# A change to a kernel

A Trainium2 kernel in raw Bass. Each change is traced through the code before it is run; then its result is given, and at the end why.

## The inputs

From the reference program:

~~~python
kernel_name = 'mk_early_fusion_embed_d1_tok_img768_r4_24fd2d'
~~~

The reference program's inputs, by name, type and shape:

~~~text
x: float32 [64, 3, 84, 84]
x_txt: int32 [64, 32]
L0_tok_w0: float32 [12, 3, 3, 3]
L0_tok_s0: float32 [12]
L0_tok_b0: float32 [12]
L0_tok_wdw: float32 [588, 1, 3, 3]
L0_tok_sdw: float32 [588]
L0_tok_bdw: float32 [588]
L0_tok_wpw: float32 [588, 12, 1, 1]
L0_tok_spw: float32 [588]
L0_tok_bpw: float32 [588]
L0_tok_w1: float32 [48, 12, 4, 4]
L0_tok_s1: float32 [48]
L0_tok_b1: float32 [48]
L0_tok_w2: float32 [48, 48, 2, 2]
L0_tok_s2: float32 [48]
L0_tok_b2: float32 [48]
L0_tok_w3: float32 [192, 48, 2, 2]
L0_tok_s3: float32 [192]
L0_tok_b3: float32 [192]
L0_txt_embedding: float32 [50257, 192]
L0_txt_pos_encoding: float32 [1, 512, 192]
L0_txt_ln_g: float32 [4, 192]
L0_txt_ln_b: float32 [4, 192]
L0_txt_in_w: float32 [4, 576, 192]
L0_txt_conv_w: float32 [4, 288, 1, 3]
L0_txt_dt_w: float32 [4, 288, 288]
L0_txt_dt_b: float32 [4, 288]
L0_txt_out_w: float32 [4, 192, 288]
L0_txt_layer_scale: float32 [4, 192]
L0_txt_final_g: float32 [192]
L0_txt_final_b: float32 [192]
L0_attn_W_qkv: float32 [192, 4608]
L0_attn_b_qkv: float32 [4608]
L0_attn_W_proj: float32 [1536, 192]
L0_attn_b_proj: float32 [192]
L0_ffn_Wr: float32 [8, 192]
L0_ffn_Wi: float32 [8, 768, 192]
L0_ffn_bi: float32 [8, 768]
L0_ffn_Wo: float32 [8, 192, 768]
L0_ffn_bo: float32 [8, 192]
~~~

## The kernel

This version passes the check below. Parts that the changes do not touch are left out, as marked.

~~~python
from contextlib import ExitStack
import concourse.bass as bass
from concourse import mybir
F32 = mybir.dt.float32
F32R = mybir.dt.float32r
BF16 = mybir.dt.bfloat16
I32 = mybir.dt.int32
U32 = mybir.dt.uint32
ALU = mybir.AluOpType
ACT = mybir.ActivationFunctionType
AX_X = mybir.AxisListType.X
BATCH = 64
D = 192
HALF = D // 2
TEXT_LEN = 32
IMG_LEN = 25
SEQ = IMG_LEN + TEXT_LEN
TOKENS = BATCH * SEQ
EPS = 1e-5
# ... lines 20 to 26 stand in the diff
    T = TEXT_LEN
    seqs_per_tile = 128 // T
    tiles = BATCH * T // 128
    TG = 4
# ... lines 31 to 37 stand in the diff
        def ps(name, shape):
            return ctx.enter_context(nc.psum_tensor("txt_ps_" + name, shape, F32))
        def sem(name):
            return ctx.enter_context(nc.semaphore("txt_" + name))
        idx = sb("idx", [128, tiles], I32)
        pos = sb("pos", [128, D])
        x = sb("x", [128, tiles, D])
# ... lines 45 to 82 stand in the diff
        scale_halved = sem("scale_halved")
        out_w_ready = sem("out_w_ready")
        stats_done = sem("stats_done")
        var_ready = sem("var_ready")
        eps_added = sem("eps_added")
        rstd_ready = sem("rstd_ready")
        normed = sem("normed")
# ... lines 90 to 95 stand in the diff
        x2_sg_done = sem("x2_sg_done")
        ssm_ready = sem("ssm_ready")
        dt_done = sem("dt_done")
        dt_sg_done = sem("dt_sg_done")
        gate_done = sem("gate_done")
        xg_ready = sem("xg_ready")
# ... lines 102 to 106 left out
        def over_steps(eng, body):
            for g in range(groups):
                body(g, 0, g)
            with eng.Fori(1, LAYERS - 1) as layer:
                for g in range(groups):
# ... lines 112 to 117 stand in the diff
        @block.sync
        def _(sp):
            sp.dma_start(idx[:], io["txt_idx"]).then_inc(idx_loaded, 16)
            for dst, name in ((pos, "txt_pos"), (ident, "ident"), (final_g, "txt_final_g"), (final_b, "txt_final_b"),
                              (ln_gb, "txt_ln_gb"), (taps, "txt_taps"), (dt_b, "txt_dt_b")):
# ... lines 123 to 129 stand in the diff
                    sp.wait_ge(out_w_ready, layer)
# ... lines 131 to 137 stand in the diff
            with sp.Fori(1, LAYERS) as layer:
                load_layer(layer)
            rows = io["h"].rearrange("(n b t) d -> b t n d", b=seqs_per_tile, t=SEQ)
            for g in range(groups):
                sp.wait_ge(final_ready, g + 1)
                for b in range(seqs_per_tile):
                    sp.dma_start(rows[b, IMG_LEN:SEQ, g * TG:(g + 1) * TG, :],
                                 x[b * T:(b + 1) * T, g * TG:(g + 1) * TG, :]).then_inc(h_stored, 16)
            sp.wait_ge(h_stored, 16 * groups * seqs_per_tile)
        @block.gpsimd
        def _(pool):
            def gather(g):
                for t in range(g * TG, (g + 1) * TG):
                    pool.indirect_dma_start(
                        out=x[:, t, :], out_offset=None, in_=io["embedding"],
                        in_offset=bass.IndirectOffsetOnAxis(ap=idx[:, t:t + 1].bitcast(U32), axis=0),
                    ).then_inc(gathered[g], 16)
# ... lines 155 to 163 stand in the diff
                pool.tensor_scalar(var_eps[:], mv[:, par, :, 1], EPS, None, ALU.add).then_inc(eps_added, 1)
                pool.wait_ge(eps_added, n + 1)
                pool.tensor_tensor(rstd[:, par, :], var_eps[:], minus_half[:], ALU.pow).then_inc(rstd_ready, 1)
# ... lines 167 to 177 stand in the diff
            gather(1)
            scale_out_weights(0)
            gather(2)
            gather(3)
            def step(i, layer, g):
                if not (isinstance(i, int) and i == steps - 1):
                    inverse_deviation(i + 1, (g + 1) % 2)
                if g == 1 and reached(layer, 1):
                    scale_out_weights(layer)
            over_steps(pool, step)
            for g in range(groups):
# ... lines 189 to 302 stand in the diff
                for t in range(TG):
                    s = dve.bn_stats(stats[:, t, :], x[:, g * TG + t, :])
                s.then_inc(stats_done, 1)
                dve.wait_ge(stats_done, n + 1)
                dve.sem_inc(wait_carrier, 1)
                for t in range(TG):
                    s = dve.bn_aggr(mv[:, par, t, :], stats[:, t, :])
                s.then_inc(var_ready, 1)
            def normalise(n, g, par):
                dve.wait_ge(rstd_ready, n + 1)
# ... lines 313 to 350 stand in the diff
                                  ALU.add).then_inc(added, 1)
            dve.wait_ge(const_loaded, 16 * 7)
            def embed(g):
                dve.wait_ge(gathered[g], 16 * TG)
                for t in range(g * TG, (g + 1) * TG):
                    dve.tensor_tensor(x[:, t, :], x[:, t, :], pos[:], ALU.add).then_inc(embedded, 1)
                dve.wait_ge(embedded, (g + 1) * TG)
            embed(0)
            statistics(0, 0, 0)
            normalise(0, 0, 0)
            def step(i, layer, g):
                more = not (isinstance(i, int) and i == steps - 1)
                if more:
                    if reached(i, 3):
                        dve.wait_ge(added, i - 2)
# ... lines 366 to 374 stand in the diff
                if reached(i, 1):
                    apply_gate(i - 1, (g - 1) % groups)
            def final_norm(g):
                dve.wait_ge(added, steps - groups + 1 + g)
                statistics(steps + g, g, g % 2)
                dve.wait_ge(rstd_ready, steps + g + 1)
                if g == 0:
                    dve.wait_ge(turned, 2 * steps)
                else:
                    dve.wait_ge(final_ready, g)
                for t in range(TG):
                    s = dve.scalar_tensor_tensor(xn[:, t, :], x[:, g * TG + t, :], mv[:, g % 2, t, 0:1], final_g[:],
                                                 ALU.subtract, ALU.mult)
                s.then_inc(scaled, 1)
                dve.wait_ge(scaled, g + 1)
                for t in range(TG):
                    s = dve.scalar_tensor_tensor(x[:, g * TG + t, :], xn[:, t, :], rstd[:, g % 2, t:t + 1], final_b[:],
                                                 ALU.mult, ALU.add)
# ... lines 393 to 403 left out
ROW = D + 2
SLOT = 128
# ... lines 406 to 408 left out
RING = 4
PAIR = 2 * SEQ
HEADS = 8
TILES = TOKENS // PAIR
SCALING = float(D) ** 0.5
def attention_stage(nc, io, slots, wait_carrier):
    GB = 4
    GT = GB * SEQ
    groups = BATCH // GB
# ... lines 418 to 424 left out
    PART = 4
    PARTS = ALL_BLOCKS // PART
    QK_PARTS = BLOCKS // PART
    PIECE = PART * 128
    PIECES = PARTS - QK_PARTS
    BIG, SMALL = 128, D - 128
    PIECES_AT = ((0,), (1, 2), (3,), (4, 5))
    with ExitStack() as ctx:
        def sb(name, shape, dt=F32):
            return ctx.enter_context(nc.sbuf_tensor("att_sb_" + name, shape, dt))
        def ps(name, shape):
            return ctx.enter_context(nc.psum_tensor("att_ps_" + name, shape, F32))
        def sem(name):
            return ctx.enter_context(nc.semaphore("att_" + name))
        ident = sb("ident", [128, 128])
# ... lines 440 to 448 left out
        mv = sb("mv", [PAIR, 2, 2])
        var_eps = sb("var_eps", [PAIR, 2])
        rstd = sb("rstd", [PAIR, 2])
# ... lines 452 to 455 left out
        xn = sb("xn", [PAIR, 2, 2 * BIG])
# ... lines 457 to 472 left out
        earlier = sb("earlier", [PAIR, 2, PAIR])
# ... lines 474 to 480 left out
        rows = sb("rows", [PAIR, RING, 2, ROW])
# ... lines 482 to 491 left out
        before = sb("before", [PAIR, 2, EXPERTS])
# ... lines 493 to 510 left out
        ring_ps = ps("ring_ps", [128, 2, 512])
# ... lines 512 to 514 left out
        out_ps = ps("out_ps", [BIG, 2, 512])
# ... lines 516 to 552 left out
        v_stored = [sem("v_stored_%d" % i) for i in range(PIECES)]
# ... lines 554 to 605 left out
        def _(sp):
            def store(group, par):
                sp.wait_ge(h1_ready, group * 2 + 2)
                sp.sem_inc(wait_carrier, 1)
                sp.dma_start(io["out"][bass.ds(group * GT, GT), :].rearrange("(t p) d -> p t d", p=PAIR), h1[:, par]
                             ).then_inc(h1_stored[par], 16)
            def load(group, par):
                if reached(group, 2):
                    sp.wait_ge(h_biased, group - 1)
                    sp.wait_ge(normed, group - 1)
                    sp.sem_inc(wait_carrier, 1)
                sp.dma_start(h_in[:, par], io["h"][bass.ds(group * GT, GT), :].rearrange("(t p) d -> p t d", p=PAIR)
                             ).then_inc(h_loaded[par], 16)
            def store_values(group, pieces):
                for piece in pieces:
                    t, part = divmod(piece, PIECES)
                    sp.wait_ge(v_read, group * 2 * PIECES + (piece + 1))
                    sp.sem_inc(wait_carrier, 1)
                    sp.dma_start(io["v"][bass.ds(group * GT + t * PAIR, PAIR), part * PIECE:(part + 1) * PIECE],
                                 v_tok[:, part, :]).then_inc(v_stored[part], 16)
            def load_values(group, j):
                b = group * GB + j
                for part in range(PIECES):
                    sp.wait_ge(v_stored[part], (group * 2 + (j // 2 + 1)) * 16)
                    sp.sem_inc(wait_carrier, 1)
# ... lines 631 to 685 left out
        def _(pool):
# ... lines 687 to 697 left out
            def add_bias(group, par, k):
# ... lines 699 to 702 left out
                for t in range(2):
                    last = pool.tensor_tensor(h1[:, par, t, :], h_in[:, par, t, :], proj_b[:], ALU.add)
# ... lines 705 to 761 left out
            def turn(group, par):
                pe.wait_ge(normed, group + 1)
                slot = ring_slot(group, par, 0)
                for h in range(2):
                    for t in range(2):
                        last = pe.transpose(slot[:, h * GT + t * PAIR:h * GT + (t + 1) * PAIR],
                                            xn[:, t, h * BIG:(h + 1) * BIG], ident[0:PAIR, 0:PAIR])
                last.then_inc(ring_done, 1)
# ... lines 770 to 1269 left out
REG = IMG // GRID
C0, C1, C2 = 3, 12, 48
SETS = 10
PER_SET = 5
UNITS = 4
UI = 8
IN_ROWS = PER_SET * C0 * 3
LANES = PER_SET * C1
XI = REG * (REG + 2)
PE_UNIT = UNITS - 1
ONES_ROW = (1.0, 16.0)
def image_stage(nc, io, wait_carrier):
# ... lines 1282 to 1284 left out
    RPX = REG * REG
    PIX = UI * RPX
    TAPS, SPOTS = 16, 9
# ... lines 1288 to 1290 left out
    RUN = BI * SPOTS
    P_DW, P_SDW, P_BDW, P_BPW, P_LEN = 0, 9, 10, 11, 12
# ... lines 1293 to 1297 left out
    STRIP = OUT_X * BATCH // 4
# ... lines 1299 to 1331 left out
    for use in (("conv1", LAST - 1, 0), ("conv1", LAST - 1, 1), ("conv2", LATE), ("conv1", LAST, 0), ("conv3", LATE),
                ("conv1", LAST, 1), ("conv2", LATE + 1), ("conv3", LATE + 1)):
        enter_ring(*use)
    with ExitStack() as ctx:
        def sb(name, shape, dt=F32):
            return ctx.enter_context(nc.sbuf_tensor("img_sb_" + name, shape, dt))
        def ps(name, shape):
            return ctx.enter_context(nc.psum_tensor("img_ps_" + name, shape, F32))
        def sem(name):
            return ctx.enter_context(nc.semaphore("img_" + name))
# ... lines 1342 to 1349 left out
        par = sb("par", [128, SETS, P_LEN])
# ... lines 1351 to 1357 left out
        taps = sb("taps", [128, 2, TAPS, RUN])
# ... lines 1359 to 1614 left out
        def _(act):
# ... lines 1616 to 1629 left out
            def take_depthwise(s, j):
# ... lines 1631 to 1634 left out
                act.activation(y1_pe[:, j].rearrange("p (b n) -> p b n", b=2), ring[:, k % 2, :, 0:2 * RPX], ACT.Gelu,
                               scale=par[:, s, P_SDW:P_SDW + 1], bias=par[:, s, P_BDW:P_BDW + 1]).then_inc(ring_emptied, 1)
            def make_taps(s, i):
# ... lines 1638 to 1641 left out
                for dy in range(4):
                    dst = taps[:, b, 4 * dy:4 * dy + 4, at:at + UI * SPOTS].rearrange("p d (b g v e) -> p b d g v e", b=4, v=3, e=3)
                    src = y2[:].rearrange("p b (d n) -> p b d n", d=4)[:, :, :, 0:2 * REG * 3].rearrange(
                        "p b d (g v w e) -> p w b d g v e", v=3, w=4, e=3)[:, dy]
                    last = act.activation(dst, src, ACT.Gelu, bias=par[:, s, P_BPW:P_BPW + 1])
                last.then_inc(taps_ready, 1)
            def take_conv1(s, b):
                k = ring_at["conv1", s, b]
                act.wait_ge(ring_filled, k + 1)
                for bank in range(2):
                    src = ring[:, k % 2, bank, 0:PER_SET * UI * SPOTS].rearrange("p (f y x) -> p f y x", y=3, x=3 * PER_SET)
                    at = b * BI + bank * UI
                    for ry in range(GRID):
# ... lines 1655 to 1660 left out
                        last = act.activation(dst, src[:, :, 0:ny, from_x:from_x + nx], ACT.Gelu,
                                              scale=sb1[:, 0:1], bias=sb1[:, 1:2])
                last.then_inc(ring_emptied, 1)
            def take_conv2(k):
                act.wait_ge(ring_filled, ring_at["conv2", k] + 1)
                for a in range(2):
                    src = ring[:, ring_at["conv2", k] % 2, a, 0:4 * STRIP].rearrange("p (d n e) -> p d n e", d=2, e=2)
                    dst = z2[:, :, a * STRIP:(a + 1) * STRIP].rearrange("p (d e) n -> p d n e", d=2)
                    last = act.activation(dst, src, ACT.Gelu, scale=sb2[:, 0:1], bias=sb2[:, 1:2])
# ... lines 1670 to 1723 left out
        def _(dve):
# ... lines 1725 to 1728 left out
            for s in range(SETS):
# ... lines 1730 to 1733 left out
                dve.tensor_scalar(total, window(s, *ORDER[0]), tap(s, *ORDER[0]), None, ALU.mult).then_inc(dw_tap, 1)
# ... lines 1735 to 1738 left out
def expert_stage(nc, io, slots, wait_carrier):
# ... lines 1740 to 1743 left out
    HB = FB // 2
    with ExitStack() as ctx:
        def sb(name, shape, dt=F32):
            return ctx.enter_context(nc.sbuf_tensor("moe_sb_" + name, shape, dt))
        def ps(name, shape):
            return ctx.enter_context(nc.psum_tensor("moe_ps_" + name, shape, F32))
        def sem(name):
            return ctx.enter_context(nc.semaphore("moe_" + name))
        ident = sb("ident", [128, 128])
# ... lines 1753 to 1767 left out
        turned = sem("turned")
# ... lines 1769 to 1785 left out
        def _(sp):
            sp.dma_start(ident[:], io["ident"]).then_inc(ident_loaded, 16)
            def load_rows(s, i):
                row = sp.value_load(slots[0:1, 0, bass.ds(s, 1)], min_val=0, max_val=SPARE)
                if reached(s, AHEAD):
                    sp.wait_ge(added, (s - (AHEAD - 1)) * 16)
                    sp.sem_inc(wait_carrier, 1)
# ... lines 1793 to 1797 left out
            def load_up(s, par):
                expert, changed = weights_of(s)
                if reached(s, 2):
                    sp.wait_ge(up_done, (s - 1) * 2)
                    sp.sem_inc(wait_carrier, 1)
                    sp.wait_ge(hidden_ready, (s - 1) * FB)
                    sp.sem_inc(wait_carrier, 1)
# ... lines 1805 to 1809 left out
            def load_down(s, par):
                expert, changed = weights_of(s)
                if reached(s, 2):
                    sp.wait_ge(bias_added, s - 1)
                    sp.sem_inc(wait_carrier, 1)
# ... lines 1815 to 1834 left out
        def _(pool):
            def add(s, i, k):
                pool.wait_ge(result_ready, s + 1)
                pool.sem_inc(wait_carrier, 1)
                if reached(s, 1):
                    pool.wait_ge(added, s * 16)
                    pool.sem_inc(wait_carrier, 1)
                pool.indirect_dma_start(io["out"], bass.IndirectOffsetOnAxis(x[:, i, D:D + 1].bitcast(U32), 0),
                                        result[:, i % 2, :], None, compute_op=ALU.add).then_inc(added, 16)
# ... lines 1844 to 1846 left out
        def _(pe):
            def turn(s, i, k):
                pe.wait_ge(rows_loaded[i], (k + 1) * 16)
                if reached(s, 2):
                    pe.wait_ge(xT_ready, s - 1)
                for h in range(2):
                    last = pe.transpose(turned_ps[:, i % 2, h * SLOT:(h + 1) * SLOT],
                                        x[:, i, h * HALF:(h + 1) * HALF], ident[:])
                last.then_inc(turned, 1)
            def up(s, i, k):
                pe.wait_ge(up_loaded[i % 2], use_of_pair(i, k) * 32)
                pe.wait_ge(xT_ready, s + 1)
                for b in range(2):
                    if reached(s, 2):
                        pe.wait_ge(hidden_ready, (s - 2) * FB + (b + 1) * HB)
                    for m in range(b * HB, (b + 1) * HB):
                        for h in range(2):
                            mm = pe.matmul(up_ps[:, (i % 2) * 2 + b, (m - b * HB) * SLOT:(m - b * HB + 1) * SLOT],
                                           up_w[:, i % 2, h, m * 128:(m + 1) * 128], xT[:, i % 2, h, :],
                                           start=(h == 0), stop=(h == 1))
                    mm.then_inc(up_done, 1)
            def down_of(s, i, k):
# ... lines 1869 to 1872 left out
                for m in range(FB):
                    mm = pe.matmul(down_ps[:, i % 2, 0:D], hidden[:, i % 2, m, :],
                                   down[:, i % 2, m * D:(m + 1) * D], start=(m == 0), stop=(m == FB - 1))
                mm.then_inc(down_done, 1)
# ... lines 1877 to 1897 left out
        def _(act):
            def gelu(s, i, k):
# ... lines 1900 to 1902 left out
                for m in range(FB):
                    if m % HB == 0:
                        act.wait_ge(up_done, s * 2 + (m // HB + 1))
                    act.activation(hidden[:, i % 2, m, :],
                                   up_ps[:, (i % 2) * 2 + m // HB, (m % HB) * SLOT:(m % HB + 1) * SLOT], ACT.Gelu,
                                   bias=up_b[:, i % 2, m:m + 1]).then_inc(hidden_ready, 1)
            over_slots(act, gelu)
        @block.vector
        def _(dve):
            def take_turned(s, i, k):
                dve.wait_ge(turned, s + 1)
# ... lines 1914 to 1917 left out
            def weigh(s, i, k):
# ... lines 1919 to 1922 left out
                dve.tensor_tensor(biased[:, i % 2], down_ps[:, i % 2, 0:D], down[:, i % 2, FB * D:(FB + 1) * D],
                                  ALU.add).then_inc(bias_added, 1)
# ... lines 1925 to 1955 left out
def _layouts(a):
    import numpy as np
    P = 128
    out = {}
    out["txt_idx"] = a["x_txt"].reshape(-1, P).T
    out["txt_pos"] = np.tile(a["L0_txt_pos_encoding"][0, :TEXT_LEN], (P // TEXT_LEN, 1))
    out["embedding"] = a["L0_txt_embedding"]
    out["ident"] = np.eye(P, dtype=np.float32)
# ... lines 1964 to 1976 stand in the diff
        tail = w[..., 128:].reshape(w.shape[0], 2, HEADS // 2, 1, 128)
        return np.concatenate([w[..., :128], tail], 3).reshape(w.shape[0], -1, 128)
    qkv_w, qkv_b = a["L0_attn_W_qkv"], a["L0_attn_b_qkv"]
    own = 2 * HEADS * D
    w = np.concatenate([blocks(qkv_w[:, :own]), qkv_w[:, own:].reshape(D, -1, 128)], 1)
    out["qkv_w"] = np.stack([w[:128], np.concatenate([w[128:], w[128:]])], 1)
    out["qk_b"] = blocks(qkv_b[None, :own])[0].T
    out["v_b"] = np.tile(qkv_b[own:].reshape(HEADS, D), (SEQ, 1)).reshape(-1, PAIR, D).transpose(1, 0, 2)
    pw = a["L0_attn_W_proj"].reshape(HEADS, D, D)
    out["proj_w"] = np.concatenate([pw[:, :128], pw[:, 128:].reshape(HEADS // 2, 128, D)]).transpose(1, 0, 2)
    out["proj_b"] = np.broadcast_to(a["L0_attn_b_proj"], (PAIR, D))
    first = np.tile(np.repeat([1.0, 0.0], SEQ), 4 * HEADS // 2)
    out["mask"] = np.stack([np.stack([first, 1 - first]), np.stack([1 - first, first]) * -1e30], 1).astype(np.float32)
    f = np.float32
    xp = np.pad(a["x"], ((0, 0), (0, 0), (1, 1), (1, 1)))
# ... lines 1992 to 2014 left out
    par = np.concatenate([by_region(a["L0_tok_wdw"]), by_region(a["L0_tok_sdw"]), by_region(a["L0_tok_bdw"]), by_region(a["L0_tok_bpw"])], 2)
# ... lines 2016 to 2019 left out
    for r in range(PER_SET):
        own = slice(r * C1, (r + 1) * C1)
# ... lines 2022 to 2061 left out
def kernel(**inputs):
# ... lines 2063 to 2067 left out
    io = {name: nc.dram_tensor("in_" + name, v.shape, mybir.dt.from_np(v.dtype), kind="ExternalInput").ap()
          for name, v in arrays.items()}
    io["out"] = nc.dram_tensor("out_dram", (TOKENS + SLOT, D), F32, kind="ExternalOutput").ap()
    io["h"] = nc.dram_tensor("h_dram", (TOKENS, D), F32).ap()
    io["v"] = nc.dram_tensor("v_dram", (TOKENS, HEADS * D), F32).ap()
    io["img_taps"] = nc.dram_tensor("img_taps_dram", (2, 2, LANES, 16 * 2 * UI * 9), F32).ap()
    io["dispatch"] = nc.dram_tensor("dispatch_dram", (SPARE + SLOT, ROW), F32).ap()
# ... lines 2075 to 2077 left out
~~~

## The check

Each version is built for the chip and then run in the instruction-level simulator with its race detector on. The run must end, and the outputs must be finite and agree with the reference within bounds. A version can fail by a data race, a semaphore race, a deadlock, NaN or inf, wrong values, a read of memory that it has not written, or a refusal by the build. The simulator fills memory that was never written with NaN and refuses most reads of bytes that still belong to an earlier tile.

## Change 1, to the kernel above

~~~diff
--- before.py
+++ after.py
@@ -20,7 +20,6 @@
 LN2 = 0.6931471805599453
 LAYERS = 4
 DI = 288
-DI_CHUNKS = DI // HALF
 def reached(step, n):
     return not isinstance(step, int) or step >= n
 def text_stage(nc, io, wait_carrier):
@@ -31,7 +30,11 @@
     groups = tiles // TG
     N = 128 * TG
     steps = LAYERS * groups
-    IN, C = 2 * DI_CHUNKS, DI_CHUNKS
+    TH = N // 2
+    REST = DI % 128
+    WIDTH = 2 * N + TH
+    PIECES = [(0, 0), (0, 1), (1, 0), (1, 1), (2, 0)]
+    SECOND = D - 128
     with ExitStack() as ctx:
         def sb(name, shape, dt=F32):
             return ctx.enter_context(nc.sbuf_tensor("txt_sb_" + name, shape, dt))
@@ -45,38 +48,40 @@
         ident = sb("ident", [128, 128])
         final_g = sb("final_g", [128, D])
         final_b = sb("final_b", [128, D])
-        ln_gb = sb("ln_gb", [HALF, LAYERS, 2, 2])
-        taps = sb("taps", [HALF, LAYERS, C, 3])
-        dt_b = sb("dt_b", [HALF, LAYERS, C])
-        dt_bias = sb("dt_bias", [HALF, LAYERS, C])
-        in_w = sb("in_w", [HALF, 2, 2 * DI])
-        dt_w = sb("dt_w", [HALF, C, DI])
-        out_raw = sb("out_raw", [HALF, C + 1, D])
-        half_scale = sb("half_scale", [HALF, D])
-        out_w = sb("out_w", [HALF, C, D])
+        ln_gb = sb("ln_gb", [128, LAYERS, 2, 2])
+        taps = sb("taps", [128, LAYERS, 3, 3])
+        dt_b = sb("dt_b", [128, LAYERS, 3])
+        dt_bias = sb("dt_bias", [128, LAYERS, 3])
+        in_w = sb("in_w", [128, 2, 2 * DI])
+        dt_w = sb("dt_w", [128, 3, 5 * 64])
+        out_raw = sb("out_raw", [128, 4, D])
+        half_scale = sb("half_scale", [128, D])
+        out_w = sb("out_w", [128, 3, D])
         minus_half = sb("minus_half", [128, TG])
         stats = sb("stats", [128, TG, 6])
         mv = sb("mv", [128, 2, TG, 2])
         var_eps = sb("var_eps", [128, TG])
         rstd = sb("rstd", [128, 2, TG])
         xn = sb("xn", [128, TG, D])
-        xnT = sb("xnT", [HALF, 2, N])
-        conv = sb("conv", [HALF, C, N])
-        conv_sg = sb("conv_sg", [HALF, C, N])
-        ssm = sb("ssm", [HALF, 2, C, N])
-        x2_sg = sb("x2_sg", [HALF, 2, C, N])
-        dt_sg = sb("dt_sg", [HALF, C, N])
-        gate = sb("gate", [HALF, C, N])
-        xg = sb("xg", [HALF, C, N])
-        turn_ps = ps("turn_ps", [HALF, 2, 512])
-        ring_ps = ps("ring_ps", [HALF, 4, 512])
+        xn_rest = sb("xn_rest", [128, TG // 2, 2, SECOND])
+        xnT = sb("xnT", [128, N + TH])
+        conv = sb("conv", [128, WIDTH])
+        conv_sg = sb("conv_sg", [128, WIDTH])
+        ssm = sb("ssm", [128, 2, WIDTH])
+        x2_sg = sb("x2_sg", [128, 2, WIDTH])
+        dt_sg = sb("dt_sg", [128, WIDTH])
+        gate = sb("gate", [128, WIDTH])
+        xg = sb("xg", [128, WIDTH])
+        x1_ps = ps("x1_ps", [128, 2, 512])
+        x2_ps = ps("x2_ps", [128, 2, 512])
+        rest_ps = ps("rest_ps", [128, 2, TH])
+        turn_ps = ps("turn_ps", [128, 512])
         out_ps = ps("out_ps", [128, TG, 256])
         idx_loaded = sem("idx_loaded")
         const_loaded = sem("const_loaded")
         gathered = [sem("gathered_%d" % g) for g in range(groups)]
         embedded = sem("embedded")
         consts_set = sem("consts_set")
-        dt_bias_set = sem("dt_bias_set")
         in_w_loaded = sem("in_w_loaded")
         dt_w_loaded = sem("dt_w_loaded")
         out_raw_loaded = sem("out_raw_loaded")
@@ -90,6 +95,7 @@
         turned = sem("turned")
         xnT_ready = sem("xnT_ready")
         in_done = sem("in_done")
+        centre_done = sem("centre_done")
         conv_tap = sem("conv_tap")
         conv_done = sem("conv_done")
         conv_sg_done = sem("conv_sg_done")
@@ -112,6 +118,14 @@
                     body(layer * groups + g, layer, g)
             for g in range(groups):
                 body((LAYERS - 1) * groups + g, LAYERS - 1, g)
+        def whole(c):
+            return slice(c * N, c * N + (N if c < 2 else TH))
+        def tokens(c, h):
+            return slice(c * N + h * TH, c * N + (h + 1) * TH)
+        def own(h, count):
+            return slice(64 * h, 64 * h + count)
+        def by_half(tile, c):
+            return tile[:, whole(c)].rearrange("p (h n) -> p h n", h=2)
         def next_layer(layer, g):
             return layer + 1 if g == groups - 1 else layer
         block = ctx.enter_context(nc.Block())
@@ -123,7 +137,7 @@
                 sp.dma_start(dst[:], io[name]).then_inc(const_loaded, 16)
             def load_layer(layer):
                 if reached(layer, 1):
-                    sp.wait_ge(in_done, layer * (groups * IN))
+                    sp.wait_ge(in_done, layer * (groups * 3))
                     sp.sem_inc(wait_carrier, 1)
                 sp.dma_start(in_w[:], io["txt_in_w"][layer]).then_inc(in_w_loaded, 16)
                 if reached(layer, 1):
@@ -131,7 +145,7 @@
                     sp.sem_inc(wait_carrier, 1)
                 sp.dma_start(out_raw[:], io["txt_out_w"][layer]).then_inc(out_raw_loaded, 16)
                 if reached(layer, 1):
-                    sp.wait_ge(dt_done, layer * (groups * C))
+                    sp.wait_ge(dt_done, layer * (groups * 2))
                     sp.sem_inc(wait_carrier, 1)
                 sp.dma_start(dt_w[:], io["txt_dt_w"][layer]).then_inc(dt_w_loaded, 16)
             load_layer(0)
@@ -155,9 +169,11 @@
             pool.wait_ge(idx_loaded, 16)
             gather(0)
             pool.memset(minus_half[:], -0.5).then_inc(consts_set, 1)
-            pool.wait_ge(consts_set, 1)
+            for par in range(2):
+                pool.memset(x2_sg[:, par, whole(2)], 0.0).then_inc(consts_set, 1)
+            pool.wait_ge(consts_set, 3)
             pool.wait_ge(const_loaded, 16 * 7)
-            pool.tensor_scalar(dt_bias[:], dt_b[:], -LN2, None, ALU.add).then_inc(dt_bias_set, 1)
+            pool.tensor_scalar(dt_bias[:], dt_b[:], -LN2, None, ALU.add).then_inc(consts_set, 1)
             def inverse_deviation(n, par):
                 pool.wait_ge(var_ready, n + 1)
                 pool.sem_inc(wait_carrier, 1)
@@ -167,11 +183,11 @@
             def scale_out_weights(layer):
                 pool.wait_ge(out_raw_loaded, (layer + 1) * 16)
                 pool.sem_inc(wait_carrier, 1)
-                pool.tensor_scalar(half_scale[:], out_raw[:, C, :], 0.5, None, ALU.mult).then_inc(scale_halved, 1)
+                pool.tensor_scalar(half_scale[:], out_raw[:, 3, :], 0.5, None, ALU.mult).then_inc(scale_halved, 1)
                 pool.wait_ge(scale_halved, layer + 1)
                 if reached(layer, 1):
                     pool.wait_ge(out_done, layer * groups)
-                for c in range(C):
+                for c in range(3):
                     last = pool.tensor_tensor(out_w[:, c, :], out_raw[:, c, :], half_scale[:], ALU.mult)
                 last.then_inc(out_w_ready, 1)
             inverse_deviation(0, 0)
@@ -189,114 +205,191 @@
                 inverse_deviation(steps + g, g % 2)
         @block.tensor
         def _(pe):
-            def turn(i, g):
+            def turn(i, g, rest_free):
                 pe.wait_ge(normed, i + 1)
                 if reached(i, 1):
                     pe.wait_ge(xnT_ready, i * 2)
+                for t in range(TG):
+                    last = pe.transpose(turn_ps[:, t * 128:(t + 1) * 128], xn[:, t, 0:128], ident[:])
+                last.then_inc(turned, 1)
+                rest_free()
+                for t in range(TG // 2):
+                    last = pe.transpose(rest_ps[:, 1, t * 128:(t + 1) * 128], xn_rest[:, t].rearrange("p h d -> p (h d)"), ident[:])
+                last.then_inc(turned, 1)
+            def project(out, first):
+                def tall(c, h, starts):
+                    columns = slice(first + c * 128, first + (c + 1) * 128)
+                    return pe.matmul(out[:, h, c * TH:(c + 1) * TH], in_w[:, 0, columns], xnT[:, tokens(0, h)],
+                                     start=starts, stop=not starts)
+                def short(c, h, starts):
+                    columns = slice(first + c * 128, first + (c + 1) * 128)
+                    return pe.matmul(out[:, h, c * TH:(c + 1) * TH], in_w[own(h, SECOND), 1, columns],
+                                     xnT[own(h, SECOND), N:N + TH], start=starts, stop=not starts)
                 for h in range(2):
-                    for t in range(TG):
-                        last = pe.transpose(turn_ps[:, h, t * 128:(t + 1) * 128],
-                                            xn[:, t, h * HALF:(h + 1) * HALF], ident[:])
-                    last.then_inc(turned, 1)
-            def ring_free(i, k):
-                if k == 0:
-                    if reached(i, 1):
-                        pe.wait_ge(x2_sg_done, i * C)
-                elif k < 4:
-                    if reached(i, 2):
-                        pe.wait_ge(dt_sg_done, (i - 2) * C + k)
-                elif k < 7:
-                    pe.wait_ge(conv_done, i * C + (k - 3))
-                else:
-                    pe.wait_ge(x2_sg_done, i * C + (k - 6))
+                    short(0, h, True)
+                for h in range(2):
+                    tall(0, h, False)
+                for h in range(2):
+                    tall(1, h, True)
+                for h in range(2):
+                    mm = short(1, h, False)
+                mm.then_inc(in_done, 1)
+            def project_rest():
+                columns = slice(4 * 128, 2 * DI)
+                for h in range(2):
+                    pe.matmul(rest_ps[own(h, 2 * REST), 0, :], in_w[own(h, SECOND), 1, columns],
+                              xnT[own(h, SECOND), N:N + TH], start=True, stop=False)
+                for h in range(2):
+                    mm = pe.matmul(rest_ps[own(h, 2 * REST), 0, :], in_w[:, 0, columns], xnT[:, tokens(0, h)],
+                                   start=False, stop=True)
+                mm.then_inc(in_done, 1)
             def in_projection(i, layer, g):
                 if g == 0:
                     pe.wait_ge(in_w_loaded, (layer + 1) * 16)
                 pe.wait_ge(xnT_ready, (i + 1) * 2)
-                for k in range(IN):
-                    ring_free(i, k)
-                    for h in range(2):
-                        mm = pe.matmul(ring_ps[:, (g * (IN + C) + k) % 4, :], in_w[:, h, k * HALF:(k + 1) * HALF],
-                                       xnT[:, h, :], start=(h == 0), stop=(h == 1))
-                    mm.then_inc(in_done, 1)
-            def dt_product(i, g_now, layer, g, free):
+                if reached(i, 2):
+                    pe.wait_ge(dt_sg_done, (i - 1) * 3)
+                pe.sem_inc(wait_carrier, 1)
+                project(x1_ps, 0)
+                if reached(i, 1):
+                    pe.wait_ge(x2_sg_done, i * 4)
+                pe.sem_inc(wait_carrier, 1)
+                project(x2_ps, 2 * 128)
+                project_rest()
+            def dt_product(i, layer, g, free, rest_free):
                 if g == 0:
                     pe.wait_ge(dt_w_loaded, (layer + 1) * 16)
-                pe.wait_ge(ssm_ready, (i + 1) * C)
-                for m in range(C):
-                    free(m)
-                    for c in range(C):
-                        mm = pe.matmul(ring_ps[:, (g_now * (IN + C) + IN + m) % 4, :], dt_w[:, c, m * HALF:(m + 1) * HALF],
-                                       ssm[:, g % 2, c, :], start=(c == 0), stop=(c == C - 1))
-                    mm.then_inc(dt_done, 1)
+                pe.wait_ge(ssm_ready, i + 1)
+                free()
+                pe.sem_inc(wait_carrier, 1)
+                par = g % 2
+                def tall(m, h, starts):
+                    for c in range(2):
+                        mm = pe.matmul(x1_ps[:, h, m * TH:(m + 1) * TH], dt_w[:, c, m * 128:(m + 1) * 128],
+                                       ssm[:, par, tokens(c, h)], start=(starts and c == 0), stop=(not starts and c == 1))
+                    return mm
+                def short(m, h, starts):
+                    return pe.matmul(x1_ps[:, h, m * TH:(m + 1) * TH], dt_w[own(h, 64), 2, m * 128:(m + 1) * 128],
+                                     ssm[own(h, 64), par, whole(2)], start=starts, stop=not starts)
+                for h in range(2):
+                    short(0, h, True)
+                for h in range(2):
+                    tall(0, h, False)
+                for h in range(2):
+                    tall(1, h, True)
+                for h in range(2):
+                    mm = short(1, h, False)
+                mm.then_inc(dt_done, 1)
+                rest_free()
+                pe.sem_inc(wait_carrier, 1)
+                for h in range(2):
+                    pe.matmul(rest_ps[own(h, 64), 0, :], dt_w[own(h, 64), 2, 256:320],
+                              ssm[own(h, 64), par, whole(2)], start=True, stop=False)
+                for c in range(2):
+                    for h in range(2):
+                        mm = pe.matmul(rest_ps[own(h, 64), 0, :], dt_w[:, c, 256:320], ssm[:, par, tokens(c, h)],
+                                       start=False, stop=(c == 1))
+                mm.then_inc(dt_done, 1)
             def out_product(i, layer, g):
                 if g == 0:
                     pe.wait_ge(out_w_ready, layer + 1)
-                pe.wait_ge(xg_ready, (i + 1) * C)
+                pe.wait_ge(xg_ready, i + 1)
                 if reached(i, 1):
                     pe.wait_ge(added, i)
-                for t in range(TG):
-                    for c in range(C):
-                        mm = pe.matmul(out_ps[:, t, 0:D], xg[:, c, t * 128:(t + 1) * 128], out_w[:, c, :],
-                                       start=(c == 0), stop=(c == C - 1))
+                pe.sem_inc(wait_carrier, 1)
+                def tall(t, starts):
+                    for c in range(2):
+                        mm = pe.matmul(out_ps[:, t, 0:D], xg[:, c * N + t * 128:c * N + (t + 1) * 128], out_w[:, c, :],
+                                       start=(starts and c == 0), stop=(not starts and c == 1))
+                    return mm
+                def short(t, starts):
+                    rows, at = own(t // 2, 64), 2 * N + t % 2 * 128
+                    return pe.matmul(out_ps[:, t, 0:D], xg[rows, at:at + 128], out_w[rows, 2, :], start=starts, stop=not starts)
+                for t in (0, 2):
+                    short(t, True)
+                for t in (0, 2):
+                    tall(t, False)
+                for t in (1, 3):
+                    tall(t, True)
+                for t in (1, 3):
+                    mm = short(t, False)
                 mm.then_inc(out_done, 1)
             pe.wait_ge(const_loaded, 16 * 7)
-            turn(0, 0)
+            turn(0, 0, lambda: None)
             def step(i, layer, g):
+                def rest_read():
+                    pe.wait_ge(conv_done, (i + 1) * 5)
+                    pe.wait_ge(x2_sg_done, (i + 1) * 4)
+                def rest_turned():
+                    if not (isinstance(i, int) and i == steps - 1):
+                        pe.wait_ge(xnT_ready, (i + 2) * 2)
                 in_projection(i, layer, g)
                 if reached(i, 2):
                     out_product(i - 2, layer if g >= 2 else layer - 1, (g - 2) % groups)
                 if not (isinstance(i, int) and i == steps - 1):
-                    turn(i + 1, (g + 1) % groups)
+                    turn(i + 1, (g + 1) % groups, rest_read)
                 if reached(i, 1):
-                    dt_product(i - 1, g, layer if g >= 1 else layer - 1, (g - 1) % groups,
-                               lambda m: ring_free(i, IN + m))
+                    dt_product(i - 1, layer if g >= 1 else layer - 1, (g - 1) % groups, rest_read, rest_turned)
             over_steps(pe, step)
             out_product(steps - 2, LAYERS - 1, groups - 2)
-            pe.wait_ge(conv_done, steps * C)
-            pe.wait_ge(x2_sg_done, steps * C)
-            pe.wait_ge(dt_sg_done, (steps - 1) * C)
-            dt_product(steps - 1, 0, LAYERS - 1, groups - 1, lambda m: None)
+            pe.wait_ge(dt_sg_done, (steps - 1) * 3)
+            dt_product(steps - 1, LAYERS - 1, groups - 1, lambda: None, lambda: None)
             out_product(steps - 1, LAYERS - 1, groups - 1)
         @block.scalar
         def _(act):
             def take_turned(i, layer):
                 if reached(i, 1):
-                    act.wait_ge(in_done, i * IN)
-                for h in range(2):
-                    act.wait_ge(turned, i * 2 + (h + 1))
+                    act.wait_ge(in_done, i * 3)
+                for part, src in ((0, turn_ps[:]), (1, rest_ps[:, 1, :])):
+                    act.wait_ge(turned, i * 2 + (part + 1))
                     act.sem_inc(wait_carrier, 1)
-                    act.activation(xnT[:, h, :], turn_ps[:, h, :], ACT.Identity, scale=ln_gb[:, layer, 0, h:h + 1],
-                                   bias=ln_gb[:, layer, 1, h:h + 1]).then_inc(xnT_ready, 1)
-            def gate_sigmoids(i, layer, g, slot_g):
-                for m in range(C):
-                    act.wait_ge(dt_done, i * C + (m + 1))
-                    if m == 0 and reached(i, 1):
-                        act.wait_ge(gate_done, i * C)
-                    act.sem_inc(wait_carrier, 1)
-                    act.activation(dt_sg[:, m, :], ring_ps[:, (slot_g * (IN + C) + IN + m) % 4, :], ACT.Sigmoid,
-                                   bias=dt_bias[:, layer, m:m + 1]).then_inc(dt_sg_done, 1)
+                    act.activation(xnT[:, part * N:N + part * TH], src, ACT.Identity, scale=ln_gb[:, layer, 0, part:part + 1],
+                                   bias=ln_gb[:, layer, 1, part:part + 1]).then_inc(xnT_ready, 1)
+            def gate_sigmoids(i, layer):
+                act.wait_ge(dt_done, i * 2 + 1)
+                if reached(i, 1):
+                    act.wait_ge(gate_done, i)
+                act.sem_inc(wait_carrier, 1)
+                for c in range(2):
+                    act.activation(by_half(dt_sg, c), x1_ps[:, :, c * TH:(c + 1) * TH], ACT.Sigmoid,
+                                   bias=dt_bias[:, layer, c:c + 1]).then_inc(dt_sg_done, 1)
+                act.wait_ge(dt_done, i * 2 + 2)
+                act.sem_inc(wait_carrier, 1)
+                act.activation(dt_sg[:, whole(2)], rest_ps[:, 0, :], ACT.Sigmoid,
+                               bias=dt_bias[:, layer, 2:3]).then_inc(dt_sg_done, 1)
             act.wait_ge(const_loaded, 16 * 7)
-            act.wait_ge(dt_bias_set, 1)
+            act.wait_ge(consts_set, 4)
             take_turned(0, 0)
             def step(i, layer, g):
-                for c in range(C):
-                    act.wait_ge(in_done, i * IN + (C + c + 1))
-                    if c == 0 and reached(i, 2):
-                        act.wait_ge(xg_ready, (i - 1) * C)
-                    act.activation(x2_sg[:, g % 2, c, :], ring_ps[:, (g * (IN + C) + C + c) % 4, :],
+                act.wait_ge(in_done, i * 3 + 1)
+                if reached(i, 1):
+                    act.wait_ge(ssm_ready, i)
+                act.sem_inc(wait_carrier, 1)
+                for c in range(2):
+                    act.activation(by_half(conv, c), x1_ps[:, :, c * TH:(c + 1) * TH], ACT.Copy,
+                                   scale=taps[:, layer, c, 1:2]).then_inc(centre_done, 1)
+                act.wait_ge(in_done, i * 3 + 2)
+                if reached(i, 2):
+                    act.wait_ge(gate_done, i - 1)
+                for c in range(2):
+                    act.activation(by_half(x2_sg[:, g % 2], c), x2_ps[:, :, c * TH:(c + 1) * TH],
                                    ACT.Sigmoid).then_inc(x2_sg_done, 1)
-                for c in range(C):
-                    act.wait_ge(conv_done, i * C + (c + 1))
-                    if c == 0 and reached(i, 1):
-                        act.wait_ge(ssm_ready, i * C)
-                    act.activation(conv_sg[:, c, :], conv[:, c, :], ACT.Sigmoid).then_inc(conv_sg_done, 1)
+                act.wait_ge(in_done, i * 3 + 3)
+                act.sem_inc(wait_carrier, 1)
+                act.activation(conv[:, whole(2)], rest_ps[:, 0, :], ACT.Copy, scale=taps[:, layer, 2, 1:2]).then_inc(centre_done, 1)
+                for h in range(2):
+                    act.activation(x2_sg[own(h, REST), g % 2, whole(2)], rest_ps[64 * h + REST:64 * h + 2 * REST, 0, :],
+                                   ACT.Sigmoid).then_inc(x2_sg_done, 1)
+                act.wait_ge(conv_done, i * 5 + 4)
+                act.activation(conv_sg[:, 0:2 * N], conv[:, 0:2 * N], ACT.Sigmoid).then_inc(conv_sg_done, 1)
+                act.wait_ge(conv_done, i * 5 + 5)
+                act.activation(conv_sg[:, whole(2)], conv[:, whole(2)], ACT.Sigmoid).then_inc(conv_sg_done, 1)
                 if not (isinstance(i, int) and i == steps - 1):
                     take_turned(i + 1, next_layer(layer, g))
                 if reached(i, 1):
-                    gate_sigmoids(i - 1, layer if g >= 1 else layer - 1, (g - 1) % groups, g)
+                    gate_sigmoids(i - 1, layer if g >= 1 else layer - 1)
             over_steps(act, step)
-            gate_sigmoids(steps - 1, LAYERS - 1, groups - 1, 0)
+            gate_sigmoids(steps - 1, LAYERS - 1)
         @block.vector
         def _(dve):
             def statistics(n, g, par):
@@ -313,38 +406,42 @@
                 if reached(n, 1):
                     dve.wait_ge(turned, n * 2)
                 for t in range(TG):
-                    s = dve.tensor_scalar(xn[:, t, :], x[:, g * TG + t, :], mv[:, par, t, 0:1], rstd[:, par, t:t + 1],
-                                          ALU.subtract, ALU.mult)
+                    dve.tensor_scalar(xn[:, t, 0:128], x[:, g * TG + t, 0:128], mv[:, par, t, 0:1], rstd[:, par, t:t + 1],
+                                      ALU.subtract, ALU.mult)
+                for t in range(TG):
+                    s = dve.tensor_scalar(xn_rest[:, t % 2, t // 2, :], x[:, g * TG + t, 128:D], mv[:, par, t, 0:1],
+                                          rstd[:, par, t:t + 1], ALU.subtract, ALU.mult)
                 s.then_inc(normed, 1)
-            def convolve(i, layer, g):
-                for c in range(C):
-                    seq = ring_ps[:, (g * (IN + C) + c) % 4, :].rearrange("p (s l) -> p s l", l=T)
-                    out = conv[:, c, :].rearrange("p (s l) -> p s l", l=T)
-                    dve.wait_ge(in_done, i * IN + (c + 1))
-                    dve.tensor_scalar(out, seq, taps[:, layer, c, 1:2], None, ALU.mult).then_inc(conv_tap, 1)
-                    dve.wait_ge(conv_tap, i * (2 * C) + (2 * c + 1))
+            def convolve(i, layer, first, last):
+                pieces = PIECES[first:last]
+                dve.wait_ge(centre_done, i * 3 + (3 if first == 4 else 2))
+                if first == 4:
+                    dve.wait_ge(x2_sg_done, (i + 1) * 4)
+                def source_and_sum(c, h):
+                    seq = (rest_ps[:, 0, :] if c == 2 else x1_ps[:, h, c * TH:(c + 1) * TH]).rearrange("p (s l) -> p s l", l=T)
+                    return seq, conv[:, tokens(c, h)].rearrange("p (s l) -> p s l", l=T)
+                for c, h in pieces:
+                    seq, out = source_and_sum(c, h)
                     dve.scalar_tensor_tensor(out[:, :, 1:T], seq[:, :, 0:T - 1], taps[:, layer, c, 0:1], out[:, :, 1:T],
                                              ALU.mult, ALU.add).then_inc(conv_tap, 1)
-                    dve.wait_ge(conv_tap, i * (2 * C) + (2 * c + 2))
+                for n, (c, h) in enumerate(pieces):
+                    seq, out = source_and_sum(c, h)
+                    dve.wait_ge(conv_tap, i * 5 + (first + n + 1))
                     dve.scalar_tensor_tensor(out[:, :, 0:T - 1], seq[:, :, 1:T], taps[:, layer, c, 2:3], out[:, :, 0:T - 1],
                                              ALU.mult, ALU.add).then_inc(conv_done, 1)
             def silu(i, g):
                 if reached(i, 2):
-                    dve.wait_ge(dt_done, (i - 1) * C)
-                for c in range(C):
-                    dve.wait_ge(conv_sg_done, i * C + (c + 1))
-                    dve.tensor_tensor(ssm[:, g % 2, c, :], conv[:, c, :], conv_sg[:, c, :],
-                                      ALU.mult).then_inc(ssm_ready, 1)
+                    dve.wait_ge(dt_done, (i - 1) * 2)
+                dve.wait_ge(conv_sg_done, (i + 1) * 2)
+                dve.tensor_tensor(ssm[:, g % 2], conv[:], conv_sg[:], ALU.mult).then_inc(ssm_ready, 1)
             def apply_gate(i, g):
+                dve.wait_ge(dt_sg_done, (i + 1) * 3)
+                dve.wait_ge(x2_sg_done, (i + 1) * 4)
+                dve.scalar_tensor_tensor(gate[:], dt_sg[:], 1.0, x2_sg[:, g % 2], ALU.add, ALU.mult).then_inc(gate_done, 1)
                 if reached(i, 1):
                     dve.wait_ge(out_done, i)
-                for c in range(C):
-                    dve.wait_ge(dt_sg_done, i * C + (c + 1))
-                    dve.scalar_tensor_tensor(gate[:, c, :], dt_sg[:, c, :], 1.0, x2_sg[:, g % 2, c, :],
-                                             ALU.add, ALU.mult).then_inc(gate_done, 1)
-                for c in range(C):
-                    dve.wait_ge(gate_done, i * C + (c + 1))
-                    dve.tensor_tensor(xg[:, c, :], gate[:, c, :], ssm[:, g % 2, c, :], ALU.mult).then_inc(xg_ready, 1)
+                dve.wait_ge(gate_done, i + 1)
+                dve.tensor_tensor(xg[:], gate[:], ssm[:, g % 2], ALU.mult).then_inc(xg_ready, 1)
             def add_residual(i, g):
                 dve.wait_ge(out_done, i + 1)
                 dve.tensor_tensor(x[:, g * TG:(g + 1) * TG, :], x[:, g * TG:(g + 1) * TG, :], out_ps[:, :, 0:D],
@@ -366,9 +463,11 @@
                     else:
                         embed(i + 1)
                     statistics(i + 1, (g + 1) % groups, (g + 1) % 2)
-                convolve(i, layer, g)
+                convolve(i, layer, 0, 2)
                 if more:
                     normalise(i + 1, (g + 1) % groups, (g + 1) % 2)
+                convolve(i, layer, 2, 4)
+                convolve(i, layer, 4, 5)
                 if reached(i, 2):
                     add_residual(i - 2, (g - 2) % groups)
                 silu(i, g)
@@ -1964,13 +2063,22 @@
     out["txt_final_g"] = np.broadcast_to(a["L0_txt_final_g"], (P, D))
     out["txt_final_b"] = np.broadcast_to(a["L0_txt_final_b"], (P, D))
     gb = np.stack([a["L0_txt_ln_g"], a["L0_txt_ln_b"]], 1)
-    out["txt_ln_gb"] = gb.reshape(LAYERS, 2, 2, HALF).transpose(3, 0, 1, 2)
-    out["txt_taps"] = a["L0_txt_conv_w"].reshape(LAYERS, DI_CHUNKS, HALF, 3).transpose(2, 0, 1, 3)
-    out["txt_dt_b"] = a["L0_txt_dt_b"].reshape(LAYERS, DI_CHUNKS, HALF).transpose(2, 0, 1)
-    out["txt_in_w"] = a["L0_txt_in_w"].reshape(LAYERS, 2 * DI, 2, HALF).transpose(0, 3, 2, 1)
-    out["txt_dt_w"] = a["L0_txt_dt_w"].reshape(LAYERS, DI, DI_CHUNKS, HALF).transpose(0, 3, 2, 1)
-    ow = a["L0_txt_out_w"].reshape(LAYERS, D, DI_CHUNKS, HALF).transpose(0, 3, 2, 1)
-    ls = np.broadcast_to(a["L0_txt_layer_scale"][:, None, None, :], (LAYERS, HALF, 1, D))
+    def by_rows(w):
+        tail = np.pad(w[256:], ((0, 64 - DI % 128),) + ((0, 0),) * (w.ndim - 1))
+        return np.stack([w[:128], w[128:256], np.concatenate([tail, tail])], 1)
+    def first_and_rest(w):
+        return np.stack([w[:128], np.concatenate([w[128:], w[128:]])], 1)
+    def per_layer(w, rows):
+        return np.stack([rows(w[i]) for i in range(LAYERS)])
+    out["txt_ln_gb"] = np.stack([first_and_rest(gb[i].T) for i in range(LAYERS)], 1).transpose(0, 1, 3, 2)
+    out["txt_taps"] = per_layer(a["L0_txt_conv_w"].reshape(LAYERS, DI, 3), by_rows).transpose(1, 0, 2, 3)
+    out["txt_dt_b"] = per_layer(a["L0_txt_dt_b"], by_rows).transpose(1, 0, 2)
+    in_w = a["L0_txt_in_w"]
+    in_w = np.concatenate([in_w[:, :256], in_w[:, DI:DI + 256], in_w[:, 256:DI], in_w[:, DI + 256:]], 1).transpose(0, 2, 1)
+    out["txt_in_w"] = per_layer(in_w, first_and_rest)
+    out["txt_dt_w"] = per_layer(np.pad(a["L0_txt_dt_w"].transpose(0, 2, 1), ((0, 0), (0, 0), (0, 320 - DI))), by_rows)
+    ow = per_layer(a["L0_txt_out_w"].transpose(0, 2, 1), by_rows)
+    ls = np.broadcast_to(a["L0_txt_layer_scale"][:, None, None, :], (LAYERS, P, 1, D))
     out["txt_out_w"] = np.concatenate([ow, ls], 2)
     def blocks(w):
         w = w.reshape(-1, 2, HEADS // 2, 2, D)
~~~

### Trace

1. Diff in order.
   - Constants: DI_CHUNKS is gone. Now N=512, TH=256, REST=32, WIDTH=1280, SECOND=64, with 4 groups and 16 steps.
   - Buffers: 96-row tiles become 128-row ones, and `xn_rest` is new. PSUM becomes `x1_ps`, `x2_ps`, `rest_ps`, `turn_ps`, `out_ps`.
   - Semaphores: `dt_bias_set` goes and `centre_done` arrives.
   - sp: reload thresholds change. Pool: two memsets of `x2_sg` rest are added and `consts_set` reaches 4.
   - PE: turn, projections, dt and out products are rewritten with half-height matmuls.
   - ACT: takes over the centre tap, and writes `x2_sg` with a partition shift.
   - DVE: normalise is split, convolve runs over 5 pieces, silu and gate are whole-width.
   - Layouts: row packing for taps, dt_b, in_w, dt_w, out_w and ln_gb.

2. PSUM space. x1 takes 2 banks, x2 2, rest 2·256·4 = 2048 B = 1, turn 1, out 4·256·4 = 4096 B = 2. The total is 8, exactly full. The big SBUF tiles shrink per partition (conv 6144 B to 5120 B), so no sum is needed.

3. Do the layouts match the tiles?
   - `first_and_rest` on (192,576) gives (128,2,576), which is `in_w`. Columns are x1[0:256], x2[0:256], x1 rest 32, x2 rest 32. `project(x1_ps, 0)` uses 0..255, `project(x2_ps, 2 * 128)` uses 256..511, and `project_rest` uses 512..575 (M=64).
   - `by_rows` pads 32 tail rows to 64 and doubles them. dt_w becomes (128,3,320), taps (128,4,3,3), dt_b (128,4,3); its 1-D pad tuple has length 1, which is legal.
   - out_w with ls is (4,128,4,192). ln_gb goes (128,L,part,gb) then `transpose(0, 1, 3, 2)`, matching `ln_gb[:, layer, 0, part:part + 1]`.

4. Token order of the rest. `xn_rest[:, t % 2, t // 2, :]` puts tile t in slot t%2, half t//2. Transposing slot s yields rows 64h+d at columns 128s, so half h holds tokens h·256+s·128. Matmuls pair `xnT[own(h, SECOND), N:N + TH]` with output half h. `out_product` reads rows 64(t//2), column 1024+128(t%2). Both agree. The xnT slices are 0:512 and 512:768.

5. Are padding rows 32-63 and 96-127 harmless? In `rest_ps[:, 0, :]` they hold x2 rest; the padded taps are zero there, so conv is 0 and ssm is 0. Pool zeroes all of `x2_sg[:, par, whole(2)]`. ACT overwrites only rows 0-31 and 64-95, so gate and xg are 0 there. The dt rest has zero weight columns and finite bias -LN2. All 128 rows of `rest_ps[:, 0, :]` are written by the two 64-row outputs, so nothing unwritten is read. ACT's `act.wait_ge(consts_set, 4)` orders the memsets before its writes, and DVE inherits that through `x2_sg_done`.

6. Operand legality. Shifted activations read partitions 32-63 and 96-127 and write 0-31 and 64-95, all quadrant starts with 32 rows. DVE's two-SBUF-input operations start at partition 0, so the quadrant hang does not arise. `ACT.Copy` takes a pointer scale; the Trainium skill gives `func(scale * in + bias)` and names Copy among functions with special operand handling, without forbidding a pointer scale. A small doubt remains.

7. Accumulation bits. In a bank of x1, c=0 is short(start), tall(stop); only then does c=1 start. The first_mm of c=1 clears c=0's bits after that sum is complete. The h banks interleave separately. In `rest_ps` the starts cover quadrants 0-1 and then 2-3, and no transpose falls inside an open group. In out_ps, t=0 and 1 share a bank and t=2 and 3 share one; 0 and 2 finish before 1 and 3 start. The flags are sound.

8. Row tiles colliding? `short` with h=0 and h=1 uses different row tiles. In x1, x2 and out_ps the two go to different banks. In rest_ps both go to one bank, but to partitions 0-63 and 64-127. "PSUM — Partial Sum Buffer" measures the collision per bank and quadrant, while quoting the vendor's wider wording about row tiles. By the measured rule it stays clear.

9. Shared bank rest_ps, middle trip i=5.
   - PE `project_rest` follows xnT_ready≥12 (ACT has read turned half 5) and dt_sg_done≥12 (gate_sigmoids(3) has read half 0).
   - ACT copies the centre rest and both x2 rests. DVE's convolve(4,5) waits centre_done≥18 and x2_sg_done≥24, so ACT has left the bank.
   - turn(6) calls `rest_read`: conv_done≥30 and x2_sg_done≥24, before transposing into half 1.
   - dt_product(4) calls `rest_turned`: xnT_ready≥14, before writing half 0. The next project_rest waits dt_sg_done≥15. Every handover is ordered.

10. x1_ps and x2_ps. DVE reads x1 after centre_done i·3+2, when ACT's two reads are over. dt_product(i-1) overwrites after conv_done (i+1)·5. in_projection(i+1) waits dt_sg_done i·3. At i=1 that wait is absent, but no dt product ran in step 0 and turn(1) already waited conv_done≥5. x2_ps waits `x2_sg_done, i * 4`. Tail: dt_product(15) follows conv_done≥80 from step 15 and dt_sg_done≥45.

11. SBUF reuse.
   - conv: ACT writes it after ssm_ready≥i, that is, silu(i-1) has read it. silu(i) waits conv_sg_done 2(i+1), behind conv_done 5(i+1), which also covers DVE's own read-after-write.
   - conv taps: the waits are i·5+1,2 then 3,4 then 5; increments arrive 2,2,1. They match.
   - x2_sg parity: gate_done≥i-1. dt_sg: gate_done≥n. xg: out_done≥n before its write, and gate_done≥n+1 covers its read of gate.
   - ssm parity: dt_done≥(i-1)·2 for PE's read, and for DVE's own earlier read out_done≥i-1 in add_residual(i-2), since out_product(i-2) had waited xg_ready≥i-1. xnT: in_done≥i·3. xn and xn_rest: turned≥2n.
   - Weights: in_w at 12·layer, dt_w at 8·layer, equal to 4 steps of 3 and of 2.

12. Is there a cycle? In step i PE needs for turn(i+1): normed i+2, then conv_done and x2_sg_done of step i. DVE gives normed between conv pieces, needing only pool's rstd and turned 2(i+1), produced in step i-1. Conv pieces need ACT's centre and x2 sigmoids, which need this step's projections, already issued, plus ssm_ready i and gate_done i-1 from DVE step i-1. ACT's take_turned(i+1) follows PE's turn; PE's dt rest follows take_turned; gate_sigmoids(i-1) and apply_gate(i-1) follow those. add_residual(i-2) needs out_product(i-2), whose xg_ready i-1 came in DVE step i-1. Step 0 omits dt, gate and residual; step 15 skips turn and take_turned, and `rest_turned` then adds no wait. No cycle appears.

13. sp, first reload: in_done≥12, out_w_ready≥1, dt_done≥8. The last dt of layer 0 runs in step 4, before step 5 needs dt_w_loaded≥32. It proceeds.

14. Left-out lines: the DVE tail after the step loop is not printed. The `apply_gate` and `add_residual` signatures are unchanged, so calls of the old form fit.

15. Weighing. No failing line was found. The riskiest new access is the sharing of one bank by projection rest and transposed rest, closed by `rest_read`, `rest_turned` and `pe.wait_ge(dt_sg_done, (i - 1) * 3)`. Residual doubts are the pointer scale on Copy and the two row tiles in one bank at different quadrants. The forecast is a pass.

Verdict before the run: it passes the check (chance of passing: 84 in 100).

### Result

The version passed the check. It also gave the right result on a Trainium2 chip.

## Why change 1 passed

A near version failed with a data race:

~~~text
PsumBankConflict: PSUM bank conflict (core 0): DVE READ(txt_ps_x1_ps) and the earlier Activation READ(txt_ps_x1_ps) both use PSUM bank 0, partitions 0-31, and nothing orders them: the earlier instruction is Activation instruction #369 and engine DVE is only synchronized with Activation instructions through #368.
Prior Instruction I-5374 : ACT Activation out=[dt.float32@txt_sb_conv_set+512:[[1280, 128], [1, 512]]] in=[dt.float32@txt_ps_x1_ps_set+256:[[1024, 128], [512, 2], [1, 256]], 0, dt.float32@txt_sb_taps_set+4:[[36, 128], [1, 1]], 0] func=ActivationFunctionType.Copy  update:S[txt_centre_done]++1
[cut]
~~~

From that version to this one (the hunks that bear on the fault; 13 others are left out):

~~~diff
--- before.py
+++ after.py
@@ -411,5 +415,7 @@
             def convolve(i, layer, first, last):
                 pieces = PIECES[first:last]
-                dve.wait_ge(centre_done, i * 3 + (pieces[-1][0] + 1))
+                dve.wait_ge(centre_done, i * 3 + (3 if first == 4 else 2))
+                if first == 4:
+                    dve.wait_ge(x2_sg_done, (i + 1) * 4)
                 def source_and_sum(c, h):
                     seq = (rest_ps[:, 0, :] if c == 2 else x1_ps[:, h, c * TH:(c + 1) * TH]).rearrange("p (s l) -> p s l", l=T)
~~~

The easiest place to break is PSUM shared between ACT and DVE. In each step ACT makes the centre tap of c=0 and c=1 with two activations, and each reads both banks of `x1_ps`: `x1_ps[:, :, c * TH:(c + 1) * TH]`. DVE's side taps then read the same banks. The columns can differ and the banks still clash.

`dve.wait_ge(centre_done, i * 3 + (3 if first == 4 else 2))` makes even the pieces of c=0 wait until both ACT reads are complete.

The near version waited for `pieces[-1][0] + 1`, which is 1 for `convolve(i, layer, 0, 2)`. That covers the value `conv` needs, but not the bank. The message shows it: the ACT read starts at `txt_ps_x1_ps_set+256` and writes `txt_sb_conv_set+512`, so it is the c=1 copy. DVE was synchronized only through #368, one instruction short of #369.

The rule, two engines and one bank and quadrant with reads included, comes from the message and from "PSUM — Partial Sum Buffer".

In `rest_ps`, the added `dve.wait_ge(x2_sg_done, (i + 1) * 4)` likewise keeps DVE behind ACT's two x2 reads. No run shows a failure there (not run).

The trace in hindsight. The forecast was right. Step 10 decided it: DVE reads x1 after `centre_done` i·3+2, "when ACT's two reads are over". Step 9 did the same for `rest_ps`; at i=5 the waits recount to 18 and 24. The pass settles step 6's doubt about `ACT.Copy` with a pointer scale. It also settles, for this kernel, step 8's doubt about two row tiles in one bank at different quadrants; the chip run gave the right result too. Step 15 ranked the `rest_ps` handover as riskiest, while the near version broke in `x1_ps`. Step 14 noted that the DVE calls after the loop are left out.

To carry over. When work on one PSUM tile is split between ACT and DVE, check that each wait covers every access the other engine makes to that bank and quadrant, reads and other columns included, and not just the value consumed.
